# A change to a kernel

A Trainium2 kernel in raw Bass. Each change is traced through the code before it is run; then its result is given, and at the end why.

## The inputs

From the reference program:

~~~python
kernel_name = 'mk_seq_preln_d1_jaxref_r8_da4def'
_drawn_inputs = setup_inputs
def setup_inputs(seed: int=0):
    np.random.seed(seed)
    _w = jnp.asarray
    def _L0_attn_setup():
        import jax, jax.numpy as jnp
        import numpy as np
        DIM = 128
        DIM_HEAD = 64
        HEADS = DIM // DIM_HEAD
        WINDOW = 32
        EPS = 1e-05
        def _rotate_half(x):
            x1, x2 = jnp.split(x, 2, axis=-1)
            return jnp.concatenate((-x2, x1), axis=-1)
        key = jax.random.key(seed)
        k0, k1, k2 = jax.random.split(key, 3)
        B, T = (2, 256)
        x = jax.random.normal(k0, (B, T, DIM), dtype=jnp.float32)
        ln_w = jnp.ones((DIM,), dtype=jnp.float32)
        ln_b = jnp.zeros((DIM,), dtype=jnp.float32)
        w_qkv = jax.random.normal(k1, (3 * DIM, DIM), dtype=jnp.float32) * (1.0 / np.sqrt(DIM))
        w_out = jax.random.normal(k2, (DIM, DIM), dtype=jnp.float32) * (1.0 / np.sqrt(DIM))
        return {'x': x, 'ln_w': ln_w, 'ln_b': ln_b, 'w_qkv': w_qkv, 'w_out': w_out}
    _L0_attn_in = _L0_attn_setup()
    def _L0_ffn_setup():
        import jax, jax.numpy as jnp
        import numpy as np
        E, H, I, K = (8, 128, 256, 2)
        B, S = (4, 256)
        key = jax.random.key(seed)
        k1, k2, k3, k4 = jax.random.split(key, 4)
        x = jax.random.normal(k1, (B, S, H), dtype=jnp.float32)
        router_w = jax.random.uniform(k2, (E, H), dtype=jnp.float32, minval=-1.0, maxval=1.0) / np.sqrt(H).astype(np.float32)
        w13 = jax.random.normal(k3, (E, H, 2 * I), dtype=jnp.float32) * 0.02
        w2 = jax.random.normal(k4, (E, I, H), dtype=jnp.float32) * 0.02
        return {'x': x, 'router_w': router_w, 'w13': w13, 'w2': w2}
    _L0_ffn_in = _L0_ffn_setup()
    _d = {'L0_attn_x': _L0_attn_in['x'], 'L0_attn_ln_w': _L0_attn_in['ln_w'], 'L0_attn_ln_b': _L0_attn_in['ln_b'], 'L0_attn_w_qkv': _L0_attn_in['w_qkv'], 'L0_attn_w_out': _L0_attn_in['w_out'], 'L0_ffn_router_w': _L0_ffn_in['router_w'], 'L0_ffn_w13': _L0_ffn_in['w13'], 'L0_ffn_w2': _L0_ffn_in['w2']}
    _x0 = _d['L0_attn_x']
    _d['L0_attn_x'] = jax.random.normal(jax.random.fold_in(jax.random.key(seed), 1), (4, 1024, 128), dtype=_x0.dtype)
    del _x0
    return _d
def setup_inputs(seed=0):
    import zlib
    import numpy as np
    out = dict(_drawn_inputs(seed))
    spreads = {'L0_attn_ln_w': (1.0, 0.2), 'L0_attn_ln_b': (0.0, 0.1)}
    factors = {'L0_ffn_router_w': 8.0, 'L0_ffn_w13': 8.0, 'L0_ffn_w2': 8.0}
    for name, (base, spread) in spreads.items():
        noise = np.random.default_rng([zlib.crc32(name.encode()), seed]).standard_normal(out[name].shape)
        drawn = base * np.exp(spread * noise) if base else spread * noise
        out[name] = jnp.asarray(drawn.astype(out[name].dtype))
    for name, factor in factors.items():
        out[name] = (out[name] * factor).astype(out[name].dtype)
    return out
~~~

## The kernel

This version passes the check below.

~~~python
import numpy as np
import concourse.bass as bass
from concourse import mybir
from contextlib import ExitStack
BATCH, SEQ, DIM = 4, 1024, 128
HEADS, HEAD, BLOCK = 2, 64, 32
EXPERTS, HIDDEN = 8, 256
P = 128
HALF = 512
TPH = HALF // P
TPB = SEQ // P
HALVES = BATCH * SEQ // HALF
TOKENS = BATCH * SEQ
REGION = TOKENS + P
MOE_TILES = 2 * TOKENS // P + EXPERTS - 1
ROW = DIM + 2
NOWHERE = 4 * TOKENS
WEIGHTS, CONSTS = 8 * 16, 5 * 16
EPS = 1e-5
MASKED = -1e30
def program(nc, x, ln_w, ln_b, w_qk_t, w_rot_t, w_v_in, w_out_t, router_t, w13, w2, cos, sin, ident_in,
            small_in, row_in, squares_in, out):
    F32, F32R, BF16, I32 = mybir.dt.float32, mybir.dt.float32r, mybir.dt.bfloat16, mybir.dt.int32
    ACT, ALU, AX = mybir.ActivationFunctionType, mybir.AluOpType, mybir.AxisListType
    E = EXPERTS
    expert_rows = nc.dram_tensor("expert_rows", [E * REGION + P, ROW], F32).ap()
    results = nc.dram_tensor("results", [2 * TOKENS, DIM], F32).ap()
    ctx = ExitStack()
    with ctx:
        def sb(name, shape, dt=F32):
            return ctx.enter_context(nc.sbuf_tensor(name, shape, dt))
        def sem(name):
            return ctx.enter_context(nc.semaphore(name))
        ident = sb("ident", [P, P])
        squares = sb("squares", [P, 4 * P])
        squares_bf = sb("squares_bf", [P, 4, P], BF16)
        ident_bf = squares_bf[:, 0, :]
        before_bf = squares_bf[:, 1, :]
        ones_bf = squares_bf[:, 2, :]
        mask_bf = squares_bf[:, 3, :].rearrange("p (a c) -> p a c", a=2)
        small = sb("small", [P, 2 * E])
        rows = sb("rows", [1, E * E + MOE_TILES * E + MOE_TILES])
        lnw = sb("lnw", [P, 1])
        lnb = sb("lnb", [P, 1])
        w_qk = sb("w_qk", [P, 2 * DIM])
        w_v = sb("w_v", [P, DIM])
        w_vo = sb("w_vo", [P, HEADS, DIM])
        w_rot = sb("w_rot", [P, 2 * DIM])
        w_o = sb("w_o", [P, DIM])
        w_r = sb("w_r", [P, E])
        w13_split = sb("w13_split", [P, E, 2, 2 * HIDDEN], F32R)
        w2_sb = sb("w2_sb", [P, E, 2, DIM])
        cos_sb = sb("cos_sb", [P, SEQ])
        sin_sb = sb("sin_sb", [P, SEQ])
        pad_rows = sb("pad_rows", [P, ROW])
        minus_half = sb("minus_half", [P, TPB])
        x_t = sb("x_t", [P, TPB, DIM])
        stat1 = sb("stat1", [P, TPB, 6])
        mv1 = sb("mv1", [P, TPB, 2])
        co = sb("co", [P, 9, TPB])
        var12, r12, m_r12, y_bias, var1, r1, m_r1, s_scale, s_bias = (co[:, n, :] for n in range(9))
        y_n = sb("y_n", [P, TPB, DIM])
        s_t = sb("s_t", [P, TPB, DIM])
        xn_t = sb("xn_t", [P, BLOCK + SEQ])
        q_t = sb("q_t", [P, SEQ])
        k_t = sb("k_t", [P, BLOCK + SEQ])
        rope = sb("rope", [P, 4, HALF])
        vo = sb("vo", [P, 2, TPH, HEADS, DIM])
        prob = sb("prob", [P, HEADS * TPH, 64])
        prob_t = sb("prob_t", [P, HEADS * TPH, 2, P])
        smax = sb("smax", [P, HEADS * TPH])
        ssum = sb("ssum", [P, HEADS * TPH])
        srec = sb("srec", [P, HEADS * TPH])
        x2 = sb("x2", [P, 2, TPH, DIM])
        x2_all = sb("x2_all", [P, TOKENS // P, DIM])
        stat2 = sb("stat2", [P, TPH, 6])
        mv2 = sb("mv2", [P, TPH, 2])
        ve2 = sb("ve2", [P, TPH])
        r2 = sb("r2", [P, TPH])
        rowbuf = sb("rowbuf", [P, 2, 2, TPH, ROW])
        x3_t = sb("x3_t", [P, HALF])
        slots = sb("slots", [P, 2, 2, TPH], I32)
        lg = sb("lg", [P, TPH, E])
        ex = sb("ex", [P, TPH, E])
        t8 = [sb(f"t8_{n}", [P, TPH, E]) for n in range(8)]
        t1 = [sb(f"t1_{n}", [P, TPH]) for n in range(10)]
        base = sb("base", [P, E])
        slot_f = sb("slot_f", [P, 2, TPH])
        chosen = sb("chosen", [P, TPH, E], BF16)
        run = sb("run", [P, E])
        tb = [sb(f"tb_{n}", [1, E]) for n in range(5)]
        tb_i = sb("tb_i", [1, 2, E], I32)
        tbe = sb("tbe", [1, E, E])
        tbj = [sb(f"tbj_{n}", [1, MOE_TILES, E]) for n in range(2)]
        tj = [sb(f"tj_{n}", [1, MOE_TILES]) for n in range(3)]
        pad_at = sb("pad_at", [1, E], I32)
        tile_row = sb("tile_row", [1, MOE_TILES], I32)
        tile_exp = sb("tile_exp", [1, MOE_TILES], I32)
        XB = 8
        xg = sb("xg", [P, XB, ROW])
        xg_t = sb("xg_t", [P, 2, 2, P], F32R)
        gate = sb("gate", [P, 2, HIDDEN])
        hid = sb("hid", [P, 2, HIDDEN])
        hid_t = sb("hid_t", [P, 2, 2, P])
        y_sb = sb("y_sb", [P, XB, DIM])
        res = sb("res", [P, BATCH, TPB, 2, DIM])
        w13_sb = res[:].rearrange("p b t k d -> p (b t k d)")[:, 0:E * 2 * HIDDEN].rearrange("p (e n) -> p e n", e=E)
        ps = ctx.enter_context(nc.psum_tensor("ps", [P, 8, 512], F32))
        names = """waited x2_free weights consts w_loaded w_high w_split low_ready x_loaded x_used ln1_var y_coef ln1_coef yn_ready s_ready xT_mm xT_ev q_mm k_mm
            q_read k_read q_ready k_ready values_mm0 values_mm1 values_ev0 values_ev1 sc_mm sc_max sc_sub sc_exp sc_tr
            vo_mm ao_mm x2_ready ln2_var ln2_coef x3_ready x3_copied place_ready x3T_mm x3T_ev lg_mm lg_sub
            lg_exp chosen_ready pos_mm slots_ready x2_stored0 x2_stored1 scattered
            row_2_ready pool_chain pads_known tables padded zeroed halo squares_ready
            g_mm g_silu h_ready hT_mm hT_ev y_mm y_ev
            gT_mm gT_ev
            half_summed summed out_stored  pads_ready""".split()
        S = {n: sem(n) for n in names}
        x2_stored = [S["x2_stored0"], S["x2_stored1"]]
        values_mm = [S["values_mm0"], S["values_mm1"]]
        values_ev = [S["values_ev0"], S["values_ev1"]]
        xg_loaded = [sem(f"xg_loaded{n}") for n in range(XB)]
        y_stored = [sem(f"y_stored{n}") for n in range(XB)]
        res_loaded = [sem(f"res_loaded{b}") for b in range(BATCH)]
        def wait_apart(eng, semaphore, value):
            eng.wait_ge(semaphore, value)
            eng.sem_inc(S["waited"], 1)
        class Chain:
            def __init__(self, eng, name, length):
                self.eng, self.n = eng, length
                self.sems = [sem(f"{name}{k}") for k in range(length)]
            def turn(self, count):
                assert self.n == len(self.sems), (self.n, len(self.sems))
                self.count, self.n = count, 0
            def did(self, ins):
                ins.then_inc(self.sems[self.n], 1)
            def due(self, apart=False):
                (wait_apart if apart else type(self.eng).wait_ge)(self.eng, self.sems[self.n], self.count)
                self.n += 1
            def link(self, ins, apart=False):
                self.did(ins)
                self.due(apart)
        def kept(eng, count):
            return count if isinstance(count, int) else eng.snap(count)
        def read_table(eng, table, start, count, largest):
            _, values = nc.values_load_multi_w_load_instructions(
                table[0:1, bass.ds(start, count)], engines=[eng.engine], min_val=0, max_val=largest,
                skip_runtime_bounds_check_because="the table's entries are clamped when it is made")
            return values
        def run_halves(eng, front, step):
            def two(i, first, last):
                c1, c2 = kept(eng, i + 1), kept(eng, i + 2)
                step(i, 0, None if first else kept(eng, i), c1, c2)
                step(i + 1, 1, c1, c2, None if last else kept(eng, i + 3))
            front(0, 0, 1)
            two(0, True, False)
            with eng.Fori(1, BATCH - 1) as c:
                two(c * 2, False, False)
            two(HALVES - 2, False, True)
        def last_pair(i):
            return isinstance(i, int) and i >= HALVES - 2
        x_h = x.rearrange("b (t p) d -> b p t d", p=P)
        res_h = results.rearrange("(b t p k) d -> b p t k d", t=TPB, p=P, k=2)
        out_h = out.rearrange("b (t p) d -> b p t d", p=P)
        block = ctx.enter_context(nc.Block())
        @block.sync
        def _(sp):
            sp.dma_start(x_t[:], x_h[0]).then_inc(S["x_loaded"], 16)
            for dst, src in ((ident, ident_in), (w_v, w_v_in), (w_o, w_out_t), (lnw, ln_w), (lnb, ln_b),
                             (w_qk, w_qk_t), (w_rot, w_rot_t), (w_r, router_t)):
                sp.dma_start(dst[:], src).then_inc(S["weights"], 16)
            for dst, src in ((cos_sb, cos), (sin_sb, sin), (squares, squares_in), (small, small_in), (rows, row_in)):
                sp.dma_start(dst[:], src).then_inc(S["consts"], 16)
            sp.dma_start(w13_sb, w13.rearrange("e p n -> p e n")).then_inc(S["w_loaded"], 16)
            sp.dma_start(w2_sb[:], w2.rearrange("e (c p) n -> p e c n", p=P)).then_inc(S["w_loaded"], 16)
            def store_x2(i, h, n):
                sp.wait_ge(S["x2_ready"], n)
                sp.dma_start(x2_all[:, bass.ds(i * TPH, TPH), :], x2[:, h]).then_inc(x2_stored[h], 16)
                sp.wait_ge(x2_stored[h], i // 2 * 16 + 16)
                sp.sem_inc(S["x2_free"], 1)
            def step(i, h, n0, n, n1):
                if h == 0 and not last_pair(i):
                    sp.wait_ge(S["x_used"], (i // 2 + 1) * 2)
                    sp.dma_start(x_t[:], x_h[bass.ds(i // 2 + 1, 1)].rearrange("b p t d -> p (b t) d"))\
                        .then_inc(S["x_loaded"], 16)
                store_x2(i, h, n)
            run_halves(sp, lambda i, h, n: None, step)
            sp.wait_ge(S["pads_known"], 1)
            sp.wait_ge(S["pads_ready"], 3)
            for at in read_table(sp, pad_at, 0, E, (E - 1) * REGION + TOKENS):
                sp.dma_start(expert_rows[bass.ds(at, P), :], pad_rows[:]).then_inc(S["padded"], 16)
            sp.dma_start(expert_rows[E * REGION:E * REGION + P, :], pad_rows[:]).then_inc(S["padded"], 16)
            sp.wait_ge(S["tables"], 1)
            first_rows = read_table(sp, tile_row, 0, XB, E * REGION)
            sp.wait_ge(S["scattered"], HALVES * 2 * TPH * 16)
            sp.wait_ge(S["padded"], 16 * (E + 1))
            def load_rows(at, n):
                sp.dma_start(xg[:, n, :], expert_rows[bass.ds(at, P), :]).then_inc(xg_loaded[n], 16)
            for n, at in enumerate(first_rows):
                load_rows(at, n)
            with sp.Fori(1, MOE_TILES // XB) as m:
                for n, at in enumerate(read_table(sp, tile_row, m * XB, XB, E * REGION)):
                    sp.wait_ge(y_stored[n], m * 16)
                    load_rows(at, n)
            full = MOE_TILES // XB
            for n, at in enumerate(read_table(sp, tile_row, full * XB, MOE_TILES - full * XB, E * REGION)):
                sp.wait_ge(y_stored[n], full * 16)
                load_rows(at, n)
            for n in range(XB):
                sp.wait_ge(y_stored[n], 16 * len(range(n, MOE_TILES, XB)))
            for b in range(BATCH):
                sp.dma_start(res[:, b], res_h[b]).then_inc(res_loaded[b], 16)
            for b in range(BATCH):
                for part in range(2):
                    sp.wait_ge(S["summed"], 2 * b + part + 1)
                    t = slice(part * TPH, (part + 1) * TPH)
                    sp.dma_start(out_h[b][:, t, :], x2_all[:, b * TPB + part * TPH:b * TPB + (part + 1) * TPH, :])\
                        .then_inc(S["out_stored"], 16)
            sp.wait_ge(S["out_stored"], 16 * 2 * BATCH)
        @block.gpsimd
        def _(pool):
            pool.memset(minus_half[:], -0.5).then_inc(S["pool_chain"], 1)
            pool.memset(prob_t[:], 0.0).then_inc(S["zeroed"], 1)
            pool.memset(run[:], 0.0).then_inc(S["zeroed"], 1)
            for k in range(2):
                for h in range(2):
                    pool.iota(rowbuf[:, h, k, :, DIM:DIM + 1].bitcast(I32), pattern=[[2 * P, TPH], [0, 1]],
                              base=2 * (h * HALF) + k - 2 * SEQ, channel_multiplier=2).then_inc(S["pool_chain"], 1)
            pool.wait_ge(S["pool_chain"], 5)
            pool.memset(pad_rows[:, 0:DIM], 0.0).then_inc(S["pads_ready"], 1)
            pool.memset(pad_rows[:, DIM + 1:ROW], 0.0).then_inc(S["pads_ready"], 1)
            pool.iota(pad_rows[:, DIM:DIM + 1].bitcast(I32), pattern=[[0, 1]], base=NOWHERE,
                      channel_multiplier=0).then_inc(S["pads_ready"], 1)
            ln1 = Chain(pool, "roots1_link", 7)
            ln2 = Chain(pool, "roots2_link", 1)
            def roots1(n_b):
                ln1.turn(n_b)
                var, mean = mv1[:, :, 1], mv1[:, :, 0]
                wait_apart(pool, S["ln1_var"], n_b)
                ln1.did(pool.tensor_scalar(var12, var, 1.0 + EPS, EPS * EPS, ALU.mult, ALU.add))
                ln1.due(apart=True)
                ln1.link(pool.tensor_tensor(r12, var12, minus_half[:], ALU.pow), apart=True)
                ln1.link(pool.tensor_tensor(m_r12, mean, r12, ALU.mult), apart=True)
                pool.tensor_scalar(y_bias, m_r12, -1.0, None, ALU.mult).then_inc(S["y_coef"], 1)
                ln1.link(pool.tensor_scalar(var1, var, EPS, None, ALU.add), apart=True)
                ln1.link(pool.tensor_tensor(r1, var1, minus_half[:], ALU.pow), apart=True)
                ln1.link(pool.tensor_tensor(m_r1, mean, r1, ALU.mult), apart=True)
                ln1.link(pool.tensor_scalar(s_scale, r1, 1.0, None, ALU.add), apart=True)
                pool.tensor_scalar(s_bias, m_r1, -1.0, None, ALU.mult).then_inc(S["ln1_coef"], 1)
            def rotate_q(h, n):
                wait_apart(pool, S["q_read"], n)
                pool.tensor_tensor(q_t[:, h * HALF:(h + 1) * HALF], rope[:, 0, :], rope[:, 1, :],
                                   ALU.add).then_inc(S["q_ready"], 1)
            def step(i, h, n0, n, n1):
                ln2.turn(n)
                wait_apart(pool, S["ln2_var"], n)
                ln2.link(pool.tensor_scalar(ve2[:], mv2[:, :, 1], EPS, None, ALU.add), apart=True)
                pool.tensor_tensor(r2[:], ve2[:], minus_half[:, 0:TPH], ALU.pow).then_inc(S["ln2_coef"], 1)
                if n1 is not None:
                    rotate_q(1 - h, n1)
                if h == 0 and not last_pair(i):
                    roots1(kept(pool, i // 2 + 2))
                if n0 is not None:
                    dispatch(1 - h, n0)
                place = rowbuf[:, h, :, :, DIM:DIM + 1].bitcast(I32).rearrange("p k t o -> p (k t) o")
                pool.tensor_scalar(place, place, 2.0 * SEQ, None, ALU.add).then_inc(S["place_ready"], 1)
                if n0 is not None:
                    wait_apart(pool, S["scattered"], 2 * TPH * 16 * i)
            def dispatch(h, n):
                wait_apart(pool, S["place_ready"], n)
                wait_apart(pool, S["x3_ready"], n)
                wait_apart(pool, S["x3_copied"], n)
                wait_apart(pool, S["slots_ready"], n)
                for k in range(2):
                    for t in range(TPH):
                        pool.indirect_dma_start(
                            expert_rows[:, :], bass.IndirectOffsetOnAxis(ap=slots[:, h, k, t:t + 1], axis=0),
                            rowbuf[:, h, k, t, :], None).then_inc(S["scattered"], 16)
            roots1(1)
            run_halves(pool, lambda i, h, n: rotate_q(h, n), step)
            dispatch(1, HALVES)
            def store(n):
                pool.indirect_dma_start(
                    results[:, :], bass.IndirectOffsetOnAxis(ap=xg[:, n, DIM:DIM + 1].bitcast(I32), axis=0),
                    y_sb[:, n, :], None, bounds_check=2 * TOKENS - 1, oob_is_err=False).then_inc(y_stored[n], 16)
            with pool.Fori(0, MOE_TILES // XB) as m:
                for n in range(XB):
                    wait_apart(pool, S["y_ev"], m * XB + n + 1)
                    store(n)
            for j in range(MOE_TILES // XB * XB, MOE_TILES):
                pool.wait_ge(S["y_ev"], j + 1)
                store(j % XB)
        @block.tensor
        def _(pe):
            mm, tr = pe.matmul, pe.transpose
            def transpose_x(h, n):
                pe.wait_ge(S["yn_ready"], n)
                for t in range(TPH):
                    last = tr(ps[:, 0, t * P:(t + 1) * P], y_n[:, h * TPH + t, :], ident[:])
                last.then_inc(S["xT_mm"], 1)
            def project(h, c, done):
                xt = xn_t[:, BLOCK + h * HALF:BLOCK + (h + 1) * HALF]
                mm(ps[:, 2 + 2 * c, :], w_qk[:, c * DIM:(c + 1) * DIM], xt, start=True, stop=True)
                mm(ps[:, 3 + 2 * c, :], w_rot[:, c * DIM:(c + 1) * DIM], xt, start=True, stop=True).then_inc(done, 1)
            def project_v(h, s, n):
                pe.wait_ge(S["k_read" if s else "q_read"], n)
                for t in range(TPH):
                    at = (BLOCK if s == 0 else 0) + h * HALF + t * P
                    last = mm(ps[:, 2 + 2 * s + t // 2, t % 2 * 2 * DIM:(t % 2 + 1) * 2 * DIM],
                              xn_t[:, at:at + P], w_vo[:].rearrange("p a d -> p (a d)"), start=True, stop=True)
                last.then_inc(values_mm[s], 1)
            def scores(i, h, n):
                pe.wait_ge(S["q_ready"], n)
                pe.wait_ge(S["k_ready"], n)
                for a in range(HEADS):
                    first = 1 if h == 0 else 0
                    if first:
                        mm(ps[:, a, 0:64], ident_bf, mask_bf[:, 0, :], start=True, stop=True)
                    mm(ps[:, a, 64 * first:64 * TPH], ident_bf,
                       mask_bf[:, 1:2, :].to_broadcast([P, TPH - first, 64]), start=not first, stop=True,
                       skip_group_check=True)
                for t in range(TPH):
                    for g in range(P // BLOCK):
                        at = h * HALF + t * P + g * BLOCK
                        for a in range(HEADS):
                            last = mm(ps[g * BLOCK:(g + 1) * BLOCK, a, t * 64:(t + 1) * 64],
                                      q_t[a * HEAD:(a + 1) * HEAD, at:at + BLOCK],
                                      k_t[a * HEAD:(a + 1) * HEAD, at:at + 2 * BLOCK],
                                      start=False, stop=True, skip_group_check=True)
                last.then_inc(S["sc_mm"], 1)
            def values(i, h, n):
                pe.wait_ge(S["sc_tr"], n)
                for t in range(TPH):
                    for a in range(HEADS):
                        for s in range(2):
                            last = mm(ps[:, 1, t * P:(t + 1) * P], prob_t[:, a * TPH + t, 1 - s, :],
                                      vo[:, s, t, a, :], start=(a == 0 and s == 0), stop=(a == 1 and s == 1))
                last.then_inc(S["ao_mm"], 1)
            def transpose_x3(h, n):
                pe.wait_ge(S["x3_ready"], n)
                for t in range(TPH):
                    last = tr(ps[:, 6, t * P:(t + 1) * P], rowbuf[:, h, 0, t, 0:DIM], ident[:])
                last.then_inc(S["x3T_mm"], 1)
            def logits(n):
                pe.wait_ge(S["x3T_ev"], n)
                for t in range(TPH):
                    last = mm(ps[:, 7, t * E:(t + 1) * E], x3_t[:, t * P:(t + 1) * P], w_r[:], start=True, stop=True)
                last.then_inc(S["lg_mm"], 1)
            def positions(n):
                pe.wait_ge(S["chosen_ready"], n)
                mm(ps[:, 7, 64:64 + TPH * E], before_bf, chosen[:].rearrange("p t e -> p (t e)"),
                   start=True, stop=True, skip_group_check=True)
                for t in range(TPH - 1):
                    later = TPH - 1 - t
                    mm(ps[:, 7, 64 + (t + 1) * E:64 + TPH * E], ones_bf,
                       chosen[:, t:t + 1, :].to_broadcast([P, later, E]), start=False, stop=True,
                       skip_group_check=True)
                for t in range(TPH):
                    last = mm(ps[:, 7, 64 + TPH * E:64 + (TPH + 1) * E], ones_bf, chosen[:, t, :],
                              start=False, stop=True, skip_group_check=True)
                last.then_inc(S["pos_mm"], 1)
            def front(i, h, n):
                transpose_x(h, n)
                pe.wait_ge(S["xT_ev"], n)
                project(h, 0, S["q_mm"])
                project(h, 1, S["k_mm"])
                project_v(h, 0, n)
                pe.wait_ge(S["squares_ready"], 1)
                scores(i, h, n)
                project_v(h, 1, n)
            def step(i, h, n0, n, n1):
                if n1 is not None:
                    transpose_x(1 - h, n1)
                pe.wait_ge(values_ev[1], n)
                values(i, h, n)
                if n1 is not None:
                    pe.wait_ge(S["xT_ev"], n1)
                    project(1 - h, 0, S["q_mm"])
                    project(1 - h, 1, S["k_mm"])
                if n0 is not None:
                    positions(n0)
                if n1 is not None:
                    project_v(1 - h, 0, n1)
                    scores(i + 1, 1 - h, n1)
                transpose_x3(h, n)
                logits(n)
                if n1 is not None:
                    project_v(1 - h, 1, n1)
            pe.wait_ge(S["weights"], WEIGHTS)
            for a in range(HEADS):
                d = slice(a * HEAD, (a + 1) * HEAD)
                last = mm(ps[:, 4 + a, 0:DIM], w_v[d, :], w_o[d, :], start=True, stop=True)
            last.then_inc(S["vo_mm"], 1)
            pe.wait_ge(S["halo"], 3)
            pe.wait_ge(S["zeroed"], 2)
            run_halves(pe, front, step)
            positions(HALVES)
            def rows_t(j, n, p):
                pe.wait_ge(xg_loaded[n], (j // XB + 1) * 16)
                tr(ps[:, 2 + p, 0:P], xg[:, n, 0:DIM], ident[:]).then_inc(S["gT_mm"], 1)
            def hidden(j, p, e):
                pe.wait_ge(S["low_ready"], j + 1)
                mm(ps[:, p, :], xg_t[:, p, 0, :], w13_split[:, bass.ds(e, 1), 1, :], start=True, stop=False)
                mm(ps[:, p, :], xg_t[:, p, 0, :], w13_split[:, bass.ds(e, 1), 0, :], start=False, stop=False)
                mm(ps[:, p, :], xg_t[:, p, 1, :], w13_split[:, bass.ds(e, 1), 0, :], start=False, stop=True)\
                    .then_inc(S["g_mm"], 1)
            def hidden_t(j, p):
                pe.wait_ge(S["h_ready"], j + 1)
                for c in range(2):
                    last = tr(ps[:, 4 + p, c * P:(c + 1) * P], hid[:, p, c * P:(c + 1) * P], ident[:])
                last.then_inc(S["hT_mm"], 1)
            def result(j, p, e):
                pe.wait_ge(S["hT_ev"], j + 1)
                for c in range(2):
                    last = mm(ps[:, 6 + p, 0:DIM], hid_t[:, p, c, :], w2_sb[:, bass.ds(e, 1), c, :],
                              start=(c == 0), stop=(c == 1))
                last.then_inc(S["y_mm"], 1)
            pe.wait_ge(S["w_loaded"], 32)
            pe.wait_ge(S["w_split"], 1)
            pe.wait_ge(S["tables"], 1)
            first = 2 + XB
            e = read_table(pe, tile_exp, 0, first, E - 1)
            rows_t(0, 0, 0)
            rows_t(1, 1, 1)
            hidden(0, 0, e[0])
            rows_t(2, 2, 0)
            hidden(1, 1, e[1])
            hidden_t(0, 0)
            def tile_turn(j, n, p, loaded, e, e_result):
                if loaded is not None:
                    pe.wait_ge(xg_loaded[n], loaded * 16)
                    tr(ps[:, 3 - p, 0:P], xg[:, n, 0:DIM], ident[:]).then_inc(S["gT_mm"], 1)
                hidden(j, p, e)
                hidden_t(j - 1, 1 - p)
                result(j - 2, p, e_result)
            for j in range(2, first):
                tile_turn(j, (j + 1) % XB, j % 2, (j + 1) // XB + 1, e[j], e[j - 2])
            full = (MOE_TILES - first) // XB
            with pe.Fori(0, full) as m:
                e = read_table(pe, tile_exp, m * XB + first - 2, XB + 2, E - 1)
                for n in range(XB):
                    tile_turn(m * XB + first + n, (first + n + 1) % XB, n % 2, m + (first + n + 1) // XB + 1,
                              e[n + 2], e[n])
            rest = first + full * XB
            e = read_table(pe, tile_exp, rest - 2, MOE_TILES - rest + 2, E - 1)
            for j in range(rest, MOE_TILES):
                tile_turn(j, (j + 1) % XB, j % 2, (j + 1) // XB + 1 if j + 1 < MOE_TILES else None,
                          e[j - rest + 2], e[j - rest])
            j = MOE_TILES
            hidden_t(j - 1, (j - 1) % 2)
            result(j - 2, j % 2, e[j - rest])
            result(j - 1, (j - 1) % 2, e[j - rest + 1])
        @block.scalar
        def _(act):
            ac = act.activation
            def normalise(i, h, n):
                act.wait_ge(S["y_coef"], kept(act, i // 2 + 1))
                for t in range(h * TPH, (h + 1) * TPH):
                    last = ac(y_n[:, t, :], x_t[:, t, :], ACT.Identity, bias=y_bias[:, t:t + 1], scale=r12[:, t:t + 1])
                last.then_inc(S["yn_ready"], 1)
                if h == 1:
                    act.wait_ge(S["yn_ready"], n)
                    act.sem_inc(S["x_used"], 1)
            def front_x(i, h, n):
                act.wait_ge(S["xT_mm"], n)
                ac(xn_t[:, BLOCK + h * HALF:BLOCK + (h + 1) * HALF], ps[:, 0, :], ACT.Identity,
                   bias=lnb[:, 0:1], scale=lnw[:, 0:1]).then_inc(S["xT_ev"], 1)
            def take_values(s, n):
                act.wait_ge(values_mm[s], n)
                ac(vo[:, s].rearrange("p t a d -> p (t a d)"), ps[:, 2 + 2 * s:4 + 2 * s, :].rearrange("p b n -> p (b n)"),
                   ACT.Copy).then_inc(values_ev[s], 1)
            def x3_ev(h, n):
                act.wait_ge(S["x3T_mm"], n)
                ac(x3_t[:], ps[:, 6, :], ACT.Copy).then_inc(S["x3T_ev"], 1)
            def copy_x3(h, n):
                act.wait_ge(S["x3_ready"], n)
                ac(rowbuf[:, h, 1, :, 0:DIM], rowbuf[:, h, 0, :, 0:DIM], ACT.Copy).then_inc(S["x3_copied"], 1)
            def residual(i, h):
                act.wait_ge(S["ln1_coef"], kept(act, i // 2 + 1))
                for t in range(h * TPH, (h + 1) * TPH):
                    last = ac(s_t[:, t, :], x_t[:, t, :], ACT.Identity, bias=s_bias[:, t:t + 1],
                              scale=s_scale[:, t:t + 1])
                last.then_inc(S["s_ready"], 1)
                if h == 1:
                    act.wait_ge(S["s_ready"], i + 1)
                    act.sem_inc(S["x_used"], 1)
            def router_exp(n):
                act.wait_ge(S["lg_sub"], n)
                ac(ex[:], lg[:], ACT.Exp).then_inc(S["lg_exp"], 1)
            def front(i, h, n):
                normalise(i, h, n)
                front_x(i, h, n)
                act.wait_ge(S["consts"], CONSTS)
                ac(squares_bf[:].rearrange("p a c -> p (a c)"), squares[:], ACT.Copy).then_inc(S["squares_ready"], 1)
                residual(i, 0)
                residual(i + 1, 1)
                take_values(0, n)
            def step(i, h, n0, n, n1):
                act.wait_ge(S["sc_sub"], n)
                ac(prob[:], prob[:], ACT.Exp, scale=float(HEAD) ** -0.5).then_inc(S["sc_exp"], 1)
                if n0 is not None:
                    router_exp(n0)
                if n1 is not None:
                    normalise(i + 1, 1 - h, n1)
                take_values(1, n)
                if n0 is not None:
                    copy_x3(1 - h, n0)
                if n1 is not None:
                    front_x(i + 1, 1 - h, n1)
                if h == 1 and n1 is not None:
                    residual(i + 1, 0)
                    act.wait_ge(S["x2_ready"], n)
                    residual(i + 2, 1)
                if n1 is not None:
                    take_values(0, n1)
                x3_ev(h, n)
            act.wait_ge(S["weights"], WEIGHTS)
            act.wait_ge(S["vo_mm"], 1)
            ac(w_vo[:], ps[:, 4:6, 0:DIM], ACT.Copy).then_inc(S["halo"], 1)
            run_halves(act, front, step)
            copy_x3(1, HALVES)
            router_exp(HALVES)
            act.wait_ge(S["w_loaded"], 32)
            ac(w13_split[:, :, 0, :], w13_sb, ACT.Copy).then_inc(S["w_high"], 1)
            def silu(j, p):
                act.wait_ge(S["g_mm"], j + 1)
                ac(gate[:, p, :], ps[:, p, 0:HIDDEN], ACT.Silu).then_inc(S["g_silu"], 1)
            def rows_ev(j, p):
                act.wait_ge(S["gT_mm"], j + 1)
                ac(xg_t[:, p, 0, :], ps[:, 2 + p, 0:P], ACT.Copy).then_inc(S["gT_ev"], 1)
            rows_ev(0, 0)
            rows_ev(1, 1)
            silu(0, 0)
            with act.Fori(0, (MOE_TILES - 3) // 2) as m:
                for n in range(2):
                    j = m * 2 + 2 + n
                    rows_ev(j, n)
                    silu(j - 1, 1 - n)
            for j in range(2 + (MOE_TILES - 3) // 2 * 2, MOE_TILES):
                rows_ev(j, j % 2)
                silu(j - 1, (j - 1) % 2)
            silu(MOE_TILES - 1, (MOE_TILES - 1) % 2)
        @block.vector
        def _(dve):
            tt, ts, red = dve.tensor_tensor, dve.tensor_scalar, dve.tensor_reduce
            ln1 = Chain(dve, "stats_link", 1)
            ln2 = Chain(dve, "ln2_link", 1)
            first_pick = Chain(dve, "first_pick_link", 7)
            second_pick = Chain(dve, "second_pick_link", 5)
            weigh = Chain(dve, "weight_link", 6)
            place = Chain(dve, "place_link", 6)
            sc = Chain(dve, "score_link", 4)
            def stats(n_b):
                ln1.turn(n_b)
                dve.wait_ge(S["x_loaded"], n_b * 16)
                for t in range(TPB):
                    last = dve.bn_stats(stat1[:, t, :], x_t[:, t, :])
                ln1.link(last, apart=True)
                for t in range(TPB):
                    last = dve.bn_aggr(mv1[:, t, :], stat1[:, t, :])
                last.then_inc(S["ln1_var"], 1)
            def rotate_parts(h, n, c, made, read):
                at = slice(h * HALF, (h + 1) * HALF)
                dve.wait_ge(made, n)
                tt(rope[:, 2 * c, :], ps[:, 2 + 2 * c, :], cos_sb[:, at], ALU.mult)
                tt(rope[:, 2 * c + 1, :], ps[:, 3 + 2 * c, :], sin_sb[:, at], ALU.mult).then_inc(read, 1)
            def rotate_k(h, n):
                dve.wait_ge(S["k_read"], n)
                tt(k_t[:, BLOCK + h * HALF:BLOCK + (h + 1) * HALF], rope[:, 2, :], rope[:, 3, :],
                   ALU.add).then_inc(S["k_ready"], 1)
            def softmax_a(i, h, n):
                sc.turn(n)
                s = ps[:, 0:2, 0:TPH * 64].rearrange("p a (t k) -> p a t k", k=64)
                dve.wait_ge(S["sc_mm"], n)
                sc.link(red(smax[:], s, AX.X, ALU.max))
                tt(prob[:].rearrange("p (a t) k -> p a t k", a=HEADS), s,
                   smax[:].rearrange("p (a t) -> p a t", a=HEADS).unsqueeze(3).to_broadcast([P, HEADS, TPH, 64]),
                   ALU.subtract).then_inc(S["sc_sub"], 1)
            def softmax_b(n0, n):
                dve.wait_ge(S["sc_exp"], n)
                sc.did(red(ssum[:], prob[:], AX.X, ALU.add))
                if n0 is not None:
                    route_start(n0)
                sc.due()
                sc.link(dve.reciprocal(srec[:], ssum[:]))
                sc.link(tt(prob[:], prob[:], srec[:].unsqueeze(2).to_broadcast([P, HEADS * TPH, 64]), ALU.mult),
                        apart=True)
                for g in range(P // BLOCK):
                    q = slice(g * BLOCK, (g + 1) * BLOCK)
                    last = dve.transpose(prob_t[q, :, :, q].rearrange("p n s q -> p (n s) q"),
                                         prob[q].rearrange("p n (s k) -> p (n s) k", k=BLOCK))
                last.then_inc(S["sc_tr"], 1)
            def sum_x2(i, h, n):
                dve.wait_ge(S["s_ready"], n)
                dve.wait_ge(S["ao_mm"], n)
                dve.wait_ge(S["x2_free"], n)
                tt(x2[:, h].rearrange("p t d -> p (t d)"), ps[:, 1, :],
                   s_t[:, h * TPH:(h + 1) * TPH, :].rearrange("p t d -> p (t d)"), ALU.add)\
                    .then_inc(S["x2_ready"], 1)
                dve.wait_ge(S["x2_ready"], n)
                for t in range(TPH):
                    last = dve.bn_stats(stat2[:, t, :], x2[:, h, t, :])
                ln2.turn(n)
                ln2.link(last, apart=True)
                for t in range(TPH):
                    last = dve.bn_aggr(mv2[:, t, :], stat2[:, t, :])
                last.then_inc(S["ln2_var"], 1)
            def second_norm(i, h, n):
                dve.wait_ge(S["ln2_coef"], n)
                for t in range(TPH):
                    last = ts(rowbuf[:, h, 0, t, 0:DIM], x2[:, h, t, :], mv2[:, t, 0:1], r2[:, t:t + 1],
                              ALU.subtract, ALU.mult)
                last.then_inc(S["x3_ready"], 1)
            per_e = lambda a: a.unsqueeze(2).to_broadcast([P, TPH, E])
            rank = small[:, 0:E].unsqueeze(1).to_broadcast([P, TPH, E])
            top_p, second_p = t1[1], t1[3]
            first, second, masked = t8[2], t8[5], t8[6]
            total, total_eps, kept_sum, kept_rec = t1[5:9]
            row_of, row_1, row_2 = t8[0], t8[1], t8[3]
            def route_start(n):
                first_pick.turn(n)
                logit = ps[:, 7, 0:TPH * E].rearrange("p (t e) -> p t e", e=E)
                dve.wait_ge(S["lg_mm"], n)
                first_pick.link(red(t1[0][:], logit, AX.X, ALU.max))
                tt(lg[:], logit, per_e(t1[0][:]), ALU.subtract).then_inc(S["lg_sub"], 1)
            def route_first(n):
                same, key, top = t8[0], t8[1], t1[2]
                weigh.turn(n)
                dve.wait_ge(S["lg_exp"], n)
                first_pick.did(red(top_p[:], ex[:], AX.X, ALU.max))
                weigh.did(red(total[:], ex[:], AX.X, ALU.add))
                first_pick.due()
                first_pick.did(tt(same[:], ex[:], per_e(top_p[:]), ALU.is_equal))
                weigh.due()
                weigh.did(dve.scalar_tensor_tensor(out=total_eps[:], in0=total[:], scalar=1e-6, in1=top_p[:],
                                                   op0=ALU.mult, op1=ALU.add))
                first_pick.due()
                first_pick.link(tt(key[:], same[:], rank, ALU.mult))
                first_pick.link(red(top[:], key[:], AX.X, ALU.max))
                first_pick.link(tt(first[:], key[:], per_e(top[:]), ALU.is_equal))
                first_pick.link(dve.scalar_tensor_tensor(out=masked[:], in0=first[:], scalar=-4.0, in1=ex[:],
                                                         op0=ALU.mult, op1=ALU.add))
            def route_second(h, n):
                same, key, top = t8[3], t8[4], t1[4]
                second_pick.turn(n)
                second_pick.link(red(second_p[:], masked[:], AX.X, ALU.max))
                second_pick.did(tt(same[:], masked[:], per_e(second_p[:]), ALU.is_equal))
                weigh.due()
                weigh.did(tt(kept_sum[:], total_eps[:], second_p[:], ALU.add))
                second_pick.due()
                second_pick.did(tt(key[:], same[:], rank, ALU.mult))
                weigh.due()
                weigh.did(dve.reciprocal(kept_rec[:], kept_sum[:]))
                second_pick.due()
                second_pick.did(red(top[:], key[:], AX.X, ALU.max))
                weigh.due()
                weigh.did(tt(rowbuf[:, h, 0, :, DIM + 1], top_p[:], kept_rec[:], ALU.mult))
                second_pick.due()
                second_pick.did(tt(second[:], key[:], per_e(top[:]), ALU.is_equal))
                weigh.due()
                weigh.did(tt(rowbuf[:, h, 1, :, DIM + 1], second_p[:], kept_rec[:], ALU.mult))
                second_pick.due()
                tt(chosen[:], first[:], second[:], ALU.add).then_inc(S["chosen_ready"], 1)
                weigh.due()
            counts = ps[:, 7, 64:64 + (TPH + 1) * E].rearrange("p (t e) -> p t e", e=E)
            def places_1(n):
                place.turn(n)
                place.did(tt(base[:], run[:], small[:, E:2 * E], ALU.add))
            def places_2(n):
                dve.wait_ge(S["pos_mm"], n)
                place.due()
                place.did(tt(row_of[:], counts[:, 0:TPH, :], base[:].unsqueeze(1).to_broadcast([P, TPH, E]), ALU.add))
            def places_3(n):
                place.due()
                place.did(tt(row_1[:], row_of[:], first[:], ALU.mult))
                tt(row_2[:], row_of[:], second[:], ALU.mult).then_inc(S["row_2_ready"], 1)
            def places_4(n):
                place.due()
                place.did(red(slot_f[:, 0, :], row_1[:], AX.X, ALU.add))
                dve.wait_ge(S["row_2_ready"], n)
                place.due()
                place.did(red(slot_f[:, 1, :], row_2[:], AX.X, ALU.add))
            def places_5(h, n):
                place.due()
                place.did(tt(run[:], counts[:, TPH, :], run[:], ALU.add))
                dve.tensor_copy(slots[:, h], slot_f[:]).then_inc(S["slots_ready"], 1)
                place.due()
            def step(i, h, n0, n, n1):
                softmax_a(i, h, n)
                softmax_b(n0, n)
                if n0 is not None:
                    route_first(n0)
                    route_second(1 - h, n0)
                if h == 0 and not last_pair(i):
                    stats(kept(dve, i // 2 + 2))
                sum_x2(i, h, n)
                if n1 is not None:
                    rotate_parts(1 - h, n1, 0, S["q_mm"], S["q_read"])
                    rotate_parts(1 - h, n1, 1, S["k_mm"], S["k_read"])
                    rotate_k(1 - h, n1)
                if n0 is not None:
                    places_1(n0)
                    places_2(n0)
                    places_3(n0)
                    places_4(n0)
                    places_5(1 - h, n0)
                second_norm(i, h, n)
            def front(i, h, n):
                dve.wait_ge(S["consts"], CONSTS)
                rotate_parts(h, n, 0, S["q_mm"], S["q_read"])
                rotate_parts(h, n, 1, S["k_mm"], S["k_read"])
                rotate_k(h, n)
            dve.sem_inc(S["x2_free"], 2)
            dve.memset(xn_t[:, 0:BLOCK], 0.0).then_inc(S["halo"], 1)
            dve.memset(k_t[:, 0:BLOCK], 0.0).then_inc(S["halo"], 1)
            stats(1)
            dve.wait_ge(S["zeroed"], 2)
            run_halves(dve, front, step)
            route_start(HALVES)
            route_first(HALVES)
            route_second(1, HALVES)
            places_1(HALVES)
            places_2(HALVES)
            places_3(HALVES)
            places_4(HALVES)
            places_5(1, HALVES)
            ct = Chain(dve, "table_link", 12)
            ct.turn(1)
            lk = ct.link
            le = rows[0:1, 0:E * E].rearrange("o (e f) -> o e f", f=E)
            jj = rows[0:1, E * E:E * E + MOE_TILES * E].rearrange("o (j e) -> o j e", e=E)
            j128 = rows[0:1, E * E + MOE_TILES * E:]
            lk(tt(tb[0][:], run[0:1, :], small[0:1, E:2 * E], ALU.add))
            dve.tensor_copy(pad_at[:], tb[0][:]).then_inc(S["pads_known"], 1)
            lk(ts(tb_i[:, 0, :], run[0:1, :], float(P - 1), None, ALU.add))
            lk(ts(tb_i[:, 1, :], tb_i[:, 0, :], 7, None, ALU.arith_shift_right))
            lk(dve.tensor_copy(tb[1][:], tb_i[:, 1, :]))
            lk(tt(tbe[:], le, tb[1][:].unsqueeze(1).to_broadcast([1, E, E]), ALU.mult))
            lk(red(tb[2][:], tbe[:], AX.X, ALU.add))
            lk(ts(tb[3][:], tb[1][:], -float(P), float(REGION), ALU.mult, ALU.add))
            lk(tt(tbj[0][:], tb[2][:].unsqueeze(1).to_broadcast([1, MOE_TILES, E]), jj, ALU.is_le))
            lk(tt(tbj[1][:], tbj[0][:], tb[3][:].unsqueeze(1).to_broadcast([1, MOE_TILES, E]), ALU.mult))
            lk(red(tj[0][:], tbj[1][:], AX.X, ALU.add))
            lk(tt(tj[1][:], tj[0][:], j128, ALU.add))
            dve.tensor_scalar(tile_row[:], tj[1][:], float(E * REGION), None, ALU.min)
            lk(red(tj[2][:], tbj[0][:], AX.X, ALU.add))
            dve.tensor_scalar(tile_exp[:], tj[2][:], float(E - 1), None, ALU.min).then_inc(S["tables"], 1)
            dve.wait_ge(S["w_high"], 1)
            tt(w13_split[:, :, 1, :], w13_sb, w13_split[:, :, 0, :].bitcast(F32), ALU.subtract)\
                .then_inc(S["w_split"], 1)
            def rows_low(j, p):
                dve.wait_ge(S["gT_ev"], j + 1)
                tt(xg_t[:, p, 1, :], ps[:, 2 + p, 0:P], xg_t[:, p, 0, :].bitcast(F32), ALU.subtract)\
                    .then_inc(S["low_ready"], 1)
            def gated(j, p):
                dve.wait_ge(S["g_silu"], j + 1)
                tt(hid[:, p, :], ps[:, p, HIDDEN:2 * HIDDEN], gate[:, p, :], ALU.mult).then_inc(S["h_ready"], 1)
            def hidden_ev(j, p):
                dve.wait_ge(S["hT_mm"], j + 1)
                dve.tensor_copy(hid_t[:, p].rearrange("p c q -> p (c q)"), ps[:, 4 + p, 0:2 * P])\
                    .then_inc(S["hT_ev"], 1)
            def result_ev(j, p, n, turn):
                dve.wait_ge(S["y_mm"], j + 1)
                if not isinstance(j, int) or j >= XB:
                    dve.wait_ge(y_stored[n], turn * 16)
                ts(y_sb[:, n, :], ps[:, 6 + p, 0:DIM], xg[:, n, DIM + 1:ROW], None, ALU.mult).then_inc(S["y_ev"], 1)
            def turn(j):
                if j + 1 < MOE_TILES:
                    rows_low(j + 1, (j + 1) % 2)
                if j >= 1:
                    hidden_ev(j - 1, (j - 1) % 2)
                gated(j, j % 2)
                if j >= 2:
                    result_ev(j - 2, j % 2, (j - 2) % XB, (j - 2) // XB)
            first = 2 + XB
            rows_low(0, 0)
            for j in range(first):
                turn(j)
            full = (MOE_TILES - first) // XB
            with dve.Fori(0, full) as m:
                for n in range(XB):
                    j = m * XB + first + n
                    rows_low(j + 1, 1 - n % 2)
                    hidden_ev(j - 1, 1 - n % 2)
                    gated(j, n % 2)
                    result_ev(j - 2, n % 2, n, m + 1)
            for j in range(first + full * XB, MOE_TILES):
                turn(j)
            j = MOE_TILES
            hidden_ev(j - 1, (j - 1) % 2)
            result_ev(j - 2, j % 2, (j - 2) % XB, (j - 2) // XB)
            result_ev(j - 1, (j - 1) % 2, (j - 1) % XB, (j - 1) // XB)
            dve.wait_ge(x2_stored[0], 16 * (HALVES // 2))
            dve.wait_ge(x2_stored[1], 16 * (HALVES // 2))
            for b in range(BATCH):
                dve.wait_ge(res_loaded[b], 16)
                for part in range(2):
                    tile = x2_all[:, b * TPB + part * TPH:b * TPB + (part + 1) * TPH, :]
                    t = slice(part * TPH, (part + 1) * TPH)
                    tt(tile, tile, res[:, b, t, 0, :], ALU.add).then_inc(S["half_summed"], 1)
                    dve.wait_ge(S["half_summed"], 2 * b + part + 1)
                    tt(tile, tile, res[:, b, t, 1, :], ALU.add).then_inc(S["summed"], 1)
def _tables():
    inv = (1.0 / np.float32(10000.0) ** (np.arange(0, HEAD, 2, dtype=np.float32) / np.float32(HEAD))).astype(np.float32)
    angle = (np.arange(SEQ, dtype=np.float32)[None, :] * inv[:, None]).astype(np.float32)
    cos = np.tile(np.cos(angle), (4, 1)).astype(np.float32)
    sin = np.sin(angle).astype(np.float32)
    sin = np.tile(np.concatenate([-sin, sin]), (2, 1)).astype(np.float32)
    k, m = np.arange(P)[:, None], np.arange(P)[None, :]
    q, key = np.arange(P)[:, None], np.arange(64)[None, :] - BLOCK
    dist = q % BLOCK - key
    seen = (dist >= 0) & (dist < BLOCK)
    start = seen & ((q >= BLOCK) | (key >= 0))
    mask = np.concatenate([np.where(s, 0.0, MASKED) for s in (start, seen)], axis=1)
    squares = np.concatenate([k == m, k < m, np.ones((P, P)), mask], axis=1).astype(np.float32)
    e = np.arange(EXPERTS)
    small = np.tile(np.concatenate([EXPERTS - e, e * REGION]).astype(np.float32), (P, 1))
    j = np.arange(MOE_TILES)
    row = np.concatenate([(e[None, :] <= e[:, None]).ravel(), np.repeat(j, EXPERTS), j * P]).astype(np.float32)
    return {"cos": cos, "sin": sin, "ident": (k == m).astype(np.float32), "small": small,
            "row": row[None, :], "squares": squares}
def kernel(L0_attn_x, L0_attn_ln_w, L0_attn_ln_b, L0_attn_w_qkv, L0_attn_w_out, L0_ffn_router_w,
           L0_ffn_w13, L0_ffn_w2):
    import concourse.bacc as bacc
    from concourse.bass_utils import run_bass_kernel_spmd
    qkv_t = np.asarray(L0_attn_w_qkv).T
    swap = np.arange(2 * DIM).reshape(-1, 2, HEAD // 2)[:, ::-1].ravel()
    arrays = {
        "x": L0_attn_x, "ln_w": np.asarray(L0_attn_ln_w)[:, None], "ln_b": np.asarray(L0_attn_ln_b)[:, None],
        "w_qk_t": qkv_t[:, :2 * DIM], "w_rot_t": qkv_t[:, swap], "w_v": np.asarray(L0_attn_w_qkv)[2 * DIM:],
        "w_out_t": np.asarray(L0_attn_w_out).T,
        "router_t": np.asarray(L0_ffn_router_w).T, "w13": L0_ffn_w13, "w2": L0_ffn_w2, **_tables(),
    }
    arrays = {n: np.ascontiguousarray(a) for n, a in arrays.items()}
    nc = bacc.Bacc("TRN2", target_bir_lowering=False, num_devices=1)
    args = [nc.dram_tensor(f"in_{n}", a.shape, mybir.dt.from_np(a.dtype), kind="ExternalInput").ap()
            for n, a in arrays.items()]
    args.append(nc.dram_tensor("out", (BATCH, SEQ, DIM), mybir.dt.float32, kind="ExternalOutput").ap())
    program(nc, *args)
    r = run_bass_kernel_spmd(nc, [{f"in_{n}": a for n, a in arrays.items()}], core_ids=[0])
    return r.results[0]["out"]
~~~

## The check

Each version is built for the chip and then run in the instruction-level simulator with its race detector on. The run must end, and the outputs must be finite and agree with the reference within bounds. A version can fail by a data race, a semaphore race, a deadlock, NaN or inf, wrong values, a read of memory that it has not written, or a refusal by the build. The simulator fills memory that was never written with NaN and refuses most reads of bytes that still belong to an earlier tile.

## Change 1, to the kernel above

~~~diff
--- before.py
+++ after.py
@@ -96,7 +96,7 @@
         pad_at = sb("pad_at", [1, E], I32)
         tile_row = sb("tile_row", [1, MOE_TILES], I32)
         tile_exp = sb("tile_exp", [1, MOE_TILES], I32)
-        XB = 8
+        XB = 10
         xg = sb("xg", [P, XB, ROW])
         xg_t = sb("xg_t", [P, 2, 2, P], F32R)
         gate = sb("gate", [P, 2, HIDDEN])
~~~

### Trace

1. One hunk: `XB = 8` becomes `XB = 10`. It resizes `xg` to [128,10,130] and `y_sb` to [128,10,128], makes ten each of `xg_loaded` and `y_stored`, and feeds every slot index, table count and loop bound in the expert phase on the sync, gpsimd, tensor and vector queues. No PSUM index uses XB.

2. Is there space? Growth is 2·520 + 2·512 = 2064 bytes per partition. Summing the declarations: about 43.4 KB through `w13_split`, 85.7 KB through `k_t`, 132.9 KB through `x2_all`, 151.5 KB through `tile_exp`. Then `xg` 5200, `xg_t`, `gate`, `hid` and `hid_t` 8192, `y_sb` 5120 and `res` 32768 give about 202,800 bytes. The Trainium skill gives about 208 KiB usable (212,992), so roughly 10 KB is left. Semaphores: 72 names, 24 in the three lists (10+10+4) and 50 chain links make 146 of the 256 on the core, of which some are reserved.

3. Sync loads. MOE_TILES = 64 + 7 = 71. The first ten rows fill slots 0..9. `sp.Fori(1, MOE_TILES // XB)` runs m = 1..6, reading entries 10..19 up to 60..69. `full = 7`, and the tail reads one entry at 70 into slot 0 after `y_stored[0]` ≥ 112. All table slices stay below 71. The last waits, `16 * len(range(n, MOE_TILES, XB))`, are 128 for slot 0 and 112 for the others.

4. Gpsimd stores. `Fori(0, 7)` covers tiles 0..69, slot n waiting `y_ev` ≥ 10m+n+1. The tail has j = 70, `store(0)`. Slot 0 gets eight stores and the other slots seven, which meets step 3 exactly.

5. Tensor queue. `first = 12`; the prologue turns j = 2..11 load tiles 3..12. At j = 9, slot 0 needs count 10//10+1 = 2, hence 32; at j = 11, slot 2, count 2. Loop: `full = (71-12)//10 = 5`, so m = 0..4 covers 12..61. Does the literal parity `n % 2` still match? Both 12 and 10 are even, so j%2 = n%2. For m = 2, n = 7: j = 39, next tile 40, slot (12+7+1)%10 = 0, count 2+2+1 = 5; tile 40 is the fifth load of slot 0. The table slice starts at 10m+10 with 12 entries; `e[n + 2]` is tile 10m+12+n and `e[n]` is two earlier. At m = 4 it ends at 61.

6. Tensor tail: `rest = 62`, table start 60, count 11. Turns 62..70 use `e[2]`..`e[10]`; j = 70 loads nothing. The closing calls are result(69, 1, e[9]) and result(70, 0, e[10]), in range and of the right tile.

7. Vector queue. Prologue turns 0..11 evacuate results 0..9 into ten fresh slots, so the skipped `y_stored` wait for `j < XB` is right. Loop j = 10m+12+n writes result 10m+10+n into slot n, waiting (m+1)·16. m = 0, n = 0: tile 10, slot 0, needs tile 0 stored. m = 4, n = 9: tile 59, slot 9, 80. The tail writes 60..68, then 69 (slot 9, 96) and 70 (slot 0, 112), each count equal to the earlier stores of that slot. `rows_low` runs through 62 in the loop and 63..70 after it.

8. Can `xg` be overwritten while read? Load of tile j waits for tile j-10's store, whose `y_ev` follows the vector read of the weight column and, through matmul order, the transpose. The store itself reads the index column and signals at completion. Each slot semaphore has one DMA in flight.

9. Can it deadlock? Result j is issued in turn j+2, which loads j+3; that load needs store j+3-10 = j-7, an earlier tile. No cycle.

10. Does the builder balk? At most 12 table values are read at once on the tensor queue instead of 10, and loop scaling is by 10 rather than a power of two. The Trainium skill does not say how many registers an engine has; nothing printed shows a limit reached. The one-entry sync read is enumerated like the others.

11. Weighing: slots, counts, parities and table ranges agree throughout. The riskiest access is the reuse of `xg` slots by `load_rows`, closed by `sp.wait_ge(y_stored[n], m * 16)`. What remains is the small register doubt of step 10. The forecast is a pass.

Verdict before the run: it passes the check (chance of passing: 87 in 100).

### Result

The version passed the check.

## Why change 1 passed

A near version failed with a data race:

~~~text
PsumBankConflict: PSUM bank conflict (core 0): PE WRITE(ps) and the earlier DVE READ(ps) both use PSUM bank 3, partitions 0-31, and nothing orders them: the earlier instruction is DVE instruction #561 and engine PE is only synchronized with DVE instructions through #559.
Prior Instruction I-3588 : DVE TensorTensor wait:S[gT_ev]>=12 out=[dt.float32r@xg_t_set+384:[[512, 128], [1, 128]]] in=[dt.float32@ps_set+1536:[[4096, 128], [1, 128]], dt.float32@xg_t_set+256:[[512, 128], [1, 128]]] op=AluOpType.subtract  update:S[low_ready]++1
[cut]
~~~

From that version to this one:

~~~diff
--- before.py
+++ after.py
@@ -97,5 +97,5 @@
         tile_row = sb("tile_row", [1, MOE_TILES], I32)
         tile_exp = sb("tile_exp", [1, MOE_TILES], I32)
-        XB = 9
+        XB = 10
         xg = sb("xg", [P, XB, ROW])
         xg_t = sb("xg_t", [P, 2, 2, P], F32R)
~~~

The place that could most easily break is the PSUM and buffer half in the loops, taken from `n % 2` rather than the tile number. On the tensor queue j = m·XB + first + n with `first = 2 + XB`. For XB = 10, both 10 and 12 are even, so n % 2 equals j % 2. The vector loop's `1 - n % 2` agrees for the same reason, and the scalar loop steps by 2 whatever XB is.

With XB = 9, first is 11. Turn 10 transposes tile 11 into `ps[:, 3 - p, 0:P]` with p = 0, bank 3. Loop turn 11 has n = 0, so p is again 0, and tile 12 also goes to bank 3. The message's DVE subtract waits `gT_ev>=12` and reads `ps_set+1536`, bank 3: it is `rows_low(11, 1)`. Nothing orders it before that transpose (the PE write is likely this one, since its own line is cut).

With XB = 10, turn 12 writes tile 13 to bank 3 after `pe.wait_ge(S["low_ready"], j + 1)` in turn 11 has waited for 12, so `rows_low(11)` is done. The deciding rule, an even XB, comes from the code.

On a chip. No chip run of this version is shown, and a pass in the simulator leaves that open.

The trace in hindsight. Step 5 decided it: "Both 12 and 10 are even, so j%2 = n%2". That is what the near version breaks. Step 1 is false in "No PSUM index uses XB": the loops run `for n in range(XB)` and pass `n % 2` as p into `ps[:, 3 - p, 0:P]`, `ps[:, p, :]` and others, so the bank chosen for a tile depends on XB. Step 11 names `load_rows` slot reuse as the riskiest access; the near run shows the riskier one is the bank choice, which step 5 had already closed. The other counts recount correctly: 146 semaphores, 202,824 bytes, slot 0's eight stores. The pass settles step 10's doubt about 12 table values read at once, for the build only.

To carry over. When a loop's unroll width changes and the body selects double-buffer halves or PSUM banks by `n % 2`, check that the width and the loop's first tile number are both even, so that each bank still alternates across the prologue and trip boundaries.
